# A change to a kernel

A Trainium2 kernel in Tile for eight cores. Each change is traced through the code before it is run; then its result is given, and at the end why.

## The inputs

From the reference program:

~~~python
kernel_name = 'mk_perceiver_d1_seqx_r8_bc90d6'
~~~

The reference program's inputs, by name, type and shape, before any split over the cores:

~~~text
x: bfloat16 [1, 128, 256]
ctx_1024: bfloat16 [1, 2048, 128]
L0_xattn_Wq: bfloat16 [256, 2048]
L0_xattn_Wk: bfloat16 [128, 2048]
L0_xattn_Wv: bfloat16 [128, 2048]
L0_xattn_Wo: bfloat16 [2048, 256]
L0_xattn_gq: bfloat16 [128]
L0_xattn_gk: bfloat16 [128]
L0_attn_gamma: bfloat16 [256]
L0_attn_beta: bfloat16 [256]
L0_attn_W_in: bfloat16 [1024, 256]
L0_attn_W_out: bfloat16 [256, 512]
L0_attn_dt: bfloat16 [512]
L0_ffn_router_w: bfloat16 [16, 256]
L0_ffn_expert_bias: bfloat16 [16]
L0_ffn_gate_proj: bfloat16 [16, 256, 224]
L0_ffn_up_proj: bfloat16 [16, 256, 224]
L0_ffn_down_proj: bfloat16 [16, 224, 256]
~~~

## The kernel

This version passes the check below.

~~~python
from concourse import bass, mybir
from concourse.masks import make_identity
AF = mybir.ActivationFunctionType
ALU = mybir.AluOpType
AX = mybir.AxisListType
BF = mybir.dt.bfloat16
F32 = mybir.dt.float32
CORES = ("core_a", "core_b", "hbm")
GROUPS = [list(range(8))]
EPS = 1e-5
GMAX = 5.0
SLOW_ENGINES = (mybir.EngineType.PE, mybir.EngineType.DVE, mybir.EngineType.Activation, mybir.EngineType.Pool)
def input_shard_spec():
    return {
        "L0_xattn_Wq": (None, CORES),
        "L0_xattn_Wk": (None, CORES),
        "L0_xattn_Wv": (None, CORES),
        "L0_xattn_Wo": (CORES, None),
        "L0_attn_W_in": (CORES, None),
        "L0_attn_W_out": (CORES, None),
        "L0_ffn_router_w": (CORES, None),
        "L0_ffn_expert_bias": (CORES,),
        "L0_ffn_gate_proj": (CORES, None, None),
        "L0_ffn_up_proj": (CORES, None, None),
        "L0_ffn_down_proj": (CORES, None, None),
    }
def kernel(tc, ins, outs):
    nc = tc.nc
    with tc.sbuf_pool(name="sb", bufs=1) as sb, tc.psum_pool(name="ps", bufs=1) as ps:
        with tc.manual_schedule(), nc.allow_non_contiguous_dma("short vectors, one element a partition"):
            body(tc, nc, ins, outs[0], sb, ps)
def body(tc, nc, ins, out, sb, ps):
    ins = {k: v[tuple(slice(None) for _ in v.shape)] for k, v in ins.items()}
    V, S, G, T = nc.vector, nc.scalar, nc.gpsimd, nc.tensor
    cnt = [0]
    BUFS = {"ks": 5, "ss": 1, "oT0": 1, "oT1": 1}
    def sbt(shape, dt, name):
        return sb.tile(shape, dt, name=name)
    def pst(shape, dt, tag):
        cnt[0] += 1
        return ps.tile(shape, dt, name=f"{tag}_{cnt[0]}", tag=tag, bufs=BUFS[tag])
    def flat(ap):
        return ap.rearrange("p a b -> p (a b)")
    S.preload_act_table_set("natural_log_exp_and_others")
    x_sb = sbt([128, 256], BF, "x_sb")
    ctx = [sbt([128, 4, 128], BF, f"ctx{g}") for g in range(4)]
    wq = sbt([128, 2, 256], BF, "wq")
    wk = sbt([128, 256], BF, "wk")
    wv = sbt([128, 256], BF, "wv")
    wo = sbt([128, 2, 256], BF, "wo")
    win = sbt([128, 256], BF, "win")
    wout = sbt([32, 512], BF, "wout")
    gp = sbt([128, 2, 2, 224], BF, "gp")
    up = sbt([128, 2, 2, 224], BF, "up")
    dp = sbt([112, 2, 2, 256], BF, "dp")
    rw = sbt([2, 256], BF, "rw")
    wt = sbt([128, 266], BF, "wt")
    gcol = sbt([128, 2], BF, "gcol")
    gam = sbt([128, 2], BF, "gam")
    bet = sbt([128, 2], BF, "bet")
    dtc = sbt([128, 4], BF, "dtc")
    ctx_v = ins["ctx_1024"][0].rearrange("(p n) c -> p n c", p=128)
    D = nc.sync.dma_start
    zer = sbt([128, 192], BF, "zer")
    V.memset(zer[:], 0.0)
    V.memset(wt[:, 256:266], 0.0)
    D(out=ctx[0][:], in_=ctx_v[:, 0:4, :])
    D(out=wk[:], in_=ins["L0_xattn_Wk"])
    D(out=ctx[1][:], in_=ctx_v[:, 4:8, :])
    D(out=x_sb[:], in_=ins["x"][0])
    D(out=wq[:], in_=ins["L0_xattn_Wq"].rearrange("(k p) n -> p k n", p=128))
    for g in range(2, 4):
        D(out=ctx[g][:], in_=ctx_v[:, 4 * g:4 * g + 4, :])
    D(out=wv[:], in_=ins["L0_xattn_Wv"])
    D(out=wo[:], in_=ins["L0_xattn_Wo"].rearrange("(h p) n -> p h n", p=128))
    D(out=dtc[:], in_=ins["L0_attn_dt"].rearrange("(c p) -> p c", p=128))
    D(out=win[:], in_=ins["L0_attn_W_in"])
    D(out=wout[:], in_=ins["L0_attn_W_out"])
    D(out=rw[:], in_=ins["L0_ffn_router_w"])
    D(out=wt[0:1, 260:262], in_=ins["L0_ffn_expert_bias"].unsqueeze(0))
    D(out=gam[:], in_=ins["L0_attn_gamma"].rearrange("(k p) -> p k", p=128))
    D(out=bet[:], in_=ins["L0_attn_beta"].rearrange("(k p) -> p k", p=128))
    for e in range(2):
        D(out=gp[:, e], in_=ins["L0_ffn_gate_proj"][e].rearrange("(k p) i -> p k i", p=128))
        D(out=up[:, e], in_=ins["L0_ffn_up_proj"][e].rearrange("(k p) i -> p k i", p=128))
        D(out=dp[:, e], in_=ins["L0_ffn_down_proj"][e].rearrange("(s p) d -> p s d", p=112))
    ident = sbt([128, 128], BF, "ident")
    make_identity(nc, ident[:])
    G.dma_start(out=gcol[:, 0:1], in_=ins["L0_xattn_gq"].unsqueeze(1))
    G.dma_start(out=gcol[:, 1:2], in_=ins["L0_xattn_gk"].unsqueeze(1))
    ss = pst([128, 512], F32, "ss")
    def warm(n, cols=190):
        for _ in range(n):
            T.matmul(ss[:, 320:320 + cols], lhsT=zer[:, 0:128], rhs=zer[:, 0:cols], start=True, stop=True, skip_group_check=True)
    warm(12, cols=192)
    eps_t = sbt([128, 1], F32, "eps_t")
    V.memset(eps_t[:], EPS)
    ek_t = sbt([128, 1], F32, "ek_t")
    V.memset(ek_t[:], 128.0 * EPS)
    eps2_t = sbt([128, 1], F32, "eps2_t")
    V.memset(eps2_t[:], EPS * EPS)
    one_bf = sbt([128, 128], BF, "one_bf")
    V.memset(one_bf[:], 1.0)
    w128 = sbt([128, 128], BF, "w128")
    V.memset(w128[:], 1.0 / 128.0)
    w256 = sbt([128, 128], BF, "w256")
    V.memset(w256[:], 1.0 / 256.0)
    sel = sbt([128, 16], BF, "sel")
    with nc.allow_low_precision("sums of one 1 and seven 0"):
        V.tensor_reduce(out=sel[:], in_=ident[:].rearrange("p (r t) -> p t r", t=16), axis=AX.X, op=ALU.add)
    def lnrs(out_ap, in_ap, name, scale=1.0, bias=None):
        tmp = sbt(list(out_ap.shape), F32, name)
        S.activation(tmp[:], in_ap, AF.Ln, scale=scale, **({} if bias is None else {"bias": bias}))
        S.activation(out_ap, tmp[:], AF.Exp, scale=-0.5)
    own = sbt([128, 8], BF, "own")
    with nc.allow_low_precision("sums of one 1 and zeros"):
        V.tensor_reduce(out=own[:], in_=ident[:].rearrange("p (r t) -> p r t", t=16), axis=AX.X, op=ALU.add)
    ctxT = [sbt([128, 4, 128], BF, f"ctxT{g}") for g in range(4)]
    sq = [sbt([128, 4, 128], BF, f"sq{u}") for u in range(8)]
    kb = [sbt([128, 512], BF, f"kb{u}") for u in range(8)]
    lk = sbt([128, 32], F32, "lk")
    rk = sbt([128, 32], F32, "rk")
    pT = sbt([128, 8, 512], BF, "pT")
    sc = sbt([128, 8, 512], F32, "sc")
    st = sbt([128, 6], F32, "st")
    mv = sbt([128, 2], F32, "mv")
    xc = sbt([128, 256], BF, "xc")
    wkT = sbt([128, 2, 128], BF, "wkT")
    xcT = sbt([128, 2, 128], BF, "xcT")
    tv = sbt([128, 1], F32, "tv")
    dg = sbt([128, 128], BF, "dg")
    gqk = sbt([128, 1], F32, "gqk")
    gqc = sbt([128, 1], F32, "gqc")
    psq = sbt([128, 2, 128], BF, "psq")
    pg = sbt([128, 2, 128], BF, "pg")
    rql = sbt([128, 2, 128], F32, "rql")
    rq = sbt([128, 2, 128], F32, "rq")
    qp = sbt([128, 2, 128], BF, "qp")
    x8 = sbt([128, 257], F32, "x8")
    rs = sbt([128, 2], F32, "rs")
    prs = sbt([128, 2], BF, "prs")
    nrs = sbt([128, 2], BF, "nrs")
    wvT = sbt([128, 2, 128], BF, "wvT")
    w2 = sbt([128, 2, 257], BF, "w2")
    rd = sbt([128, 2], F32, "rd")
    oTs = sbt([128, 2, 128], BF, "oTs")
    y0 = sbt([128, 257], F32, "y0")
    yb = sbt([128, 257], BF, "yb")
    wi_all = sbt([128, 8, 266], BF, "wi_all")
    wo_all = sbt([128, 4, 8, 32], BF, "wo_all")
    wts = sbt([128, 4, 32], BF, "wts")
    dminb = sbt([128, 1], BF, "dminb")
    dallb = sbt([1, 1], BF, "dallb")
    dmc = sbt([128, 1], F32, "dmc")
    edt = sbt([128, 4], F32, "edt")
    sdt = sbt([128, 1], F32, "sdt")
    sdtb = sbt([128, 1], BF, "sdtb")
    P = {}
    def op_bn(): V.bn_stats(st[:], x_sb[:])
    def op_agg(): V.bn_aggr(mv[:], st[:])
    def op_xc(): V.tensor_scalar(out=xc[:], in0=x_sb[:], scalar1=mv[:, 0:1], scalar2=None, op0=ALU.subtract)
    def pair_t(key, src):
        P[key] = pst([128, 2, 128], BF, "ks")
        for h in range(2):
            T.transpose(P[key][:, h, :], src[:, h * 128:(h + 1) * 128], ident[:])
    def op_xcT_t(): pair_t("xcT", xc)
    def op_xcT_e(): V.tensor_copy(out=xcT[:], in_=P["xcT"][:])
    def op_wkT_t(): pair_t("wkT", wk)
    def op_wkT_e(): V.tensor_copy(out=wkT[:], in_=P["wkT"][:])
    def op_pmm():
        P["p"] = pst([128, 2, 128], F32, "oT1")
        for h in range(2):
            for k in range(2):
                T.matmul(P["p"][:, h, :], lhsT=wq[:, k, h * 128:(h + 1) * 128], rhs=xcT[:, k, :], start=(k == 0), stop=(k == 1))
    def op_psq(): S.activation(psq[:], P["p"][:], AF.Square)
    def op_tv(): G.tensor_scalar(out=tv[:], in0=mv[:, 1:2], scalar1=EPS, scalar2=128.0 * EPS, op0=ALU.add, op1=ALU.mult)
    def op_dg(): G.tensor_scalar(out=dg[:], in0=ident[:], scalar1=tv[:], scalar2=None, op0=ALU.mult)
    def op_qs():
        P["qs"] = pst([128, 2, 128], F32, "oT0")
        T.matmul(P["qs"][:], lhsT=w128[:], rhs=psq[:], start=True, stop=False)
        T.matmul(P["qs"][:], lhsT=w128[:], rhs=dg[:].unsqueeze(1).to_broadcast([128, 2, 128]), start=False, stop=True)
    def op_rql(h): S.activation(rql[:, h], P["qs"][:, h], AF.Ln)
    def op_rqe(h): S.activation(rq[:, h], rql[:, h], AF.Exp, scale=-0.5)
    def op_gqk(): G.tensor_tensor(out=gqk[:], in0=gcol[:, 0:1], in1=gcol[:, 1:2], op=ALU.mult)
    def op_gcl(): G.tensor_scalar(out=gqc[:], in0=gqk[:], scalar1=GMAX, scalar2=-GMAX, op0=ALU.min, op1=ALU.max)
    def op_pg(): V.tensor_scalar(out=pg[:], in0=P["p"][:], scalar1=gqc[:], scalar2=None, op0=ALU.mult)
    def op_qr():
        P["qr"] = pst([128, 2, 128], F32, "oT1")
        for h in range(2):
            T.matmul(P["qr"][:, h, :], lhsT=wkT[:, h, :], rhs=pg[:, h, :], start=True, stop=True)
    def op_qp(h): V.tensor_tensor(out=qp[:, h], in0=P["qr"][:, h], in1=rq[:, h], op=ALU.mult)
    def op_tr(g):
        P["tr", g] = pst([128, 4, 128], BF, "ks")
        for n in range(4):
            T.transpose(P["tr", g][:, n, :], ctx[g][:, n, :], ident[:])
    def op_tre(g):
        if g in (1,):
            S.activation(ctxT[g][:], P["tr", g][:], AF.Copy)
        else:
            V.tensor_copy(out=ctxT[g][:], in_=P["tr", g][:])
    def op_k(u):
        h, g = divmod(u, 4)
        P["k", u] = pst([128, 512], F32, "ks")
        T.matmul(P["k", u][:], lhsT=wk[:, h * 128:(h + 1) * 128], rhs=flat(ctxT[g][:]), start=True, stop=True)
    def op_sq(u): S.activation(flat(sq[u][:]), P["k", u][:], AF.Square)
    def op_kc(u): V.tensor_copy(out=kb[u][:], in_=P["k", u][:])
    def op_kp(u): G.tensor_tensor(out=flat(sq[u][:]), in0=kb[u][:], in1=kb[u][:], op=ALU.mult)
    def op_ks(u):
        for n in range(4):
            T.matmul(ss[:, u * 4 + n:u * 4 + n + 1], lhsT=sq[u][:, n, :], rhs=one_bf[:, 0:1], start=True, stop=True, skip_group_check=True)
    def op_kl(a, b): S.activation(lk[:, 4 * a:4 * b], ss[:, 4 * a:4 * b], AF.Ln, bias=ek_t[:])
    def op_ke(a, b): S.activation(rk[:, 4 * a:4 * b], lk[:, 4 * a:4 * b], AF.Exp, scale=-0.5)
    def op_sc(u):
        h, g = divmod(u, 4)
        P["s", u] = pst([128, 4, 128], F32, "ks")
        for n in range(4):
            T.matmul(P["s", u][:, n, :], lhsT=ctxT[g][:, n, :], rhs=qp[:, h, :], start=True, stop=True)
    def op_ed(u):
        for n in range(4):
            S.activation(pT[:, u, n * 128:(n + 1) * 128], P["s", u][:, n, :], AF.Exp, scale=rk[:, 4 * u + n:4 * u + n + 1])
    def op_pm(u):
        V.tensor_tensor(
            out=sc[:, u, :].rearrange("p (n t) -> p n t", n=4), in0=P["s", u][:],
            in1=rk[:, 4 * u:4 * u + 4].unsqueeze(2).to_broadcast([128, 4, 128]), op=ALU.mult)
    def op_ex(a, b): S.activation(pT[:, a:b, :], sc[:, a:b, :], AF.Exp)
    def op_pv(u):
        h, g = divmod(u, 4)
        if g == 0:
            P["o", h] = pst([128, 512], F32, f"oT{h}")
        o = P["o", h]
        for n in range(4):
            first, last = g == 0 and n == 0, g == 3 and n == 3
            p = pT[:, u, n * 128:(n + 1) * 128]
            T.matmul(o[:, 0:128], lhsT=ctx[g][:, n, :], rhs=p, start=first, stop=last, skip_group_check=True)
            T.matmul(o[:, 128:129], lhsT=p, rhs=one_bf[:, 0:1], start=False, stop=last, skip_group_check=True)
    def op_wvT_t(): pair_t("wvT", wv)
    def op_wvT_e(): V.tensor_copy(out=wvT[:], in_=P["wvT"][:])
    def op_tree():
        prev, n = wo[:], 128
        while n:
            half = rs[:].unsqueeze(2) if n == 1 else sbt([128, 2, n], F32, f"wot{n}")[:]
            G.tensor_tensor(out=half, in0=prev[:, :, 0:n], in1=prev[:, :, n:2 * n], op=ALU.add)
            prev, n = half, n // 2
        G.tensor_scalar(out=prs[:], in0=rs[:], scalar1=1.0 / 256.0, scalar2=None, op0=ALU.mult)
        G.tensor_scalar(out=nrs[:], in0=rs[:], scalar1=-1.0 / 256.0, scalar2=None, op0=ALU.mult)
    def op_w2(h):
        P["w2", h] = pst([128, 257], F32, "ks")
        w = P["w2", h]
        T.matmul(w[:, 0:256], lhsT=wvT[:, h, :], rhs=wo[:, h, :], start=True, stop=False, skip_group_check=True)
        T.matmul(w[:, 0:256], lhsT=wvT[:, h, :], rhs=nrs[:, h:h + 1].to_broadcast([128, 256]), start=False, stop=True, skip_group_check=True)
        T.matmul(w[:, 256:257], lhsT=wvT[:, h, :], rhs=prs[:, h:h + 1], start=False, stop=True, skip_group_check=True)
    def op_w2e(h):
        if h == 0:
            S.activation(w2[:, h, :], P["w2", h][:], AF.Copy)
        else:
            V.tensor_copy(out=w2[:, h, :], in_=P["w2", h][:])
    def op_x8(): G.tensor_scalar(out=x8[:, 0:256], in0=x_sb[:], scalar1=mv[:, 0:1], scalar2=0.125, op0=ALU.subtract, op1=ALU.mult)
    def op_x8m(): G.tensor_scalar(out=x8[:, 256:257], in0=mv[:, 0:1], scalar1=0.125, scalar2=None, op0=ALU.mult)
    def op_rd(h): V.reciprocal(rd[:, h:h + 1], P["o", h][:, 128:129])
    def op_oTs(h): S.activation(oTs[:, h], P["o", h][:, 0:128], AF.Copy)
    def op_y(h):
        P["y", h] = pst([128, 257], F32, "ks")
        T.matmul(P["y", h][:], lhsT=oTs[:, h], rhs=w2[:, h, :], start=True, stop=True)
    def op_Y0(): V.scalar_tensor_tensor(out=y0[:], in0=P["y", 0][:], scalar=rd[:, 0:1], in1=x8[:], op0=ALU.mult, op1=ALU.add)
    def op_YB(): V.scalar_tensor_tensor(out=yb[:], in0=P["y", 1][:], scalar=rd[:, 1:2], in1=y0[:], op0=ALU.mult, op1=ALU.add)
    def op_wt_t():
        P["wt"] = pst([128, 260], BF, "ks")
        for k in range(2):
            T.transpose(P["wt"][:, k * 128:(k + 1) * 128], win[:, k * 128:(k + 1) * 128], ident[:])
            T.transpose(P["wt"][:, 256 + 2 * k:258 + 2 * k], rw[:, k * 128:(k + 1) * 128], ident[0:2, 0:2])
    def op_wt_e(): V.tensor_copy(out=wt[:, 0:260], in_=P["wt"][:])
    def op_wo_t():
        P["wo"] = pst([128, 4, 32], BF, "ks")
        for c in range(4):
            T.transpose(P["wo"][:, c, :], wout[:, c * 128:(c + 1) * 128], ident[0:32, 0:32])
    def op_wo_e(): S.activation(wts[:], P["wo"][:], AF.Copy)
    def op_wos():
        for c in range(4):
            T.matmul(ss[:, 56 + c:57 + c], lhsT=wout[:, c * 128:(c + 1) * 128], rhs=one_bf[0:32, 0:1], start=True, stop=True, skip_group_check=True)
    def op_wo_r(): V.tensor_copy(out=wt[:, 262:266], in_=ss[:, 56:60])
    def op_AG():
        with tc.collective(replica_groups=GROUPS, shared_outs=[wi_all[:], wo_all[:]], sems=1) as cc:
            inc = cc.remote_dma_broadcast_einops(wi_all[:], wt[:], remote_sem=cc.sems[0], repeat="R p f -> S p R f")
            inc += cc.remote_dma_broadcast_einops(wo_all[:], wts[:], remote_sem=cc.sems[0], repeat="R p c d -> S p c R d")
            cc.wait_inc(cc.sems[0], inc, acquire=[wi_all[:], wo_all[:]])
    nmb = sbt([128, 4, 128], BF, "nmb")
    pmw = sbt([128, 4], BF, "pmw")
    def op_wmean():
        a = wi_all[:, :, 262:266]
        for n in (4, 2, 1):
            t = sbt([128, n, 4], F32, f"wm{n}")
            G.tensor_tensor(out=t[:], in0=a[:, 0:n, :], in1=a[:, n:2 * n, :], op=ALU.add)
            a = t
        G.tensor_scalar(out=nmb[:], in0=a[:, 0, :].unsqueeze(2).to_broadcast([128, 4, 128]), scalar1=-1.0 / 256.0, scalar2=None, op0=ALU.mult)
        G.tensor_scalar(out=pmw[:], in0=a[:, 0, :], scalar1=1.0 / 256.0, scalar2=None, op0=ALU.mult)
    def op_dmin(): V.tensor_reduce(out=dminb[:], in_=dtc[:], axis=AX.X, op=ALU.min)
    def op_dmt():
        P["dm"] = pst([1, 128], BF, "ks")
        T.transpose(P["dm"][:], dminb[:], ident[:])
    def op_dall(): V.tensor_reduce(out=dallb[:], in_=P["dm"][:], axis=AX.X, op=ALU.min)
    def op_dmb(): T.matmul(ss[:, 40:41], lhsT=one_bf[0:1, :], rhs=dallb[:], start=True, stop=True, skip_group_check=True)
    def op_dmc(): V.tensor_copy(out=dmc[:], in_=ss[:, 40:41])
    def op_edt(): S.activation(edt[:], dtc[:], AF.Exp, scale=-1.0, bias=dmc[:], accum_out=sdt[:])
    def op_sdtb(): V.tensor_copy(out=sdtb[:], in_=sdt[:])
    ind = sbt([128, 1], BF, "ind")
    flag = sbt([1, 1], mybir.dt.int32, "flag")
    R = {}
    def op_ind(): G.tensor_tensor(out=ind[:], in0=gqk[:], in1=gqc[:], op=ALU.subtract)
    def op_fsum(): T.matmul(ss[0:1, 44:45], lhsT=ind[:], rhs=ind[:], start=True, stop=True, skip_group_check=True)
    def op_flag(): V.tensor_scalar(out=flag[:], in0=ss[0:1, 44:45], scalar1=0.0, scalar2=None, op0=ALU.is_gt)
    yr = sbt([128, 257], BF, "yr")
    def exchange_y(load=False):
        with tc.collective(replica_groups=GROUPS, shared_outs=[yr[:]], sems=1, stream="b") as cc:
            inc = cc.remote_dma_broadcast_einops(yr[:], yb[:], remote_sem=cc.sems[0], rearrange="R (S t) f -> S (R t) f")
            if load:
                R["over"] = nc.values_load(flag[0:1, 0:1], engines=SLOW_ENGINES, min_val=0, max_val=1)
            cc.wait_inc(cc.sems[0], inc, acquire=[yr[:]])
    def slow():
        w = ss[:, 64:320]
        wh = w.rearrange("p (h i) -> p h i", h=2)
        pgs = sbt([128, 256], BF, "pgs")
        qs = sbt([128, 256], BF, "qslow")
        scs = sbt([128, 16, 256], F32, "scs")
        pts = sbt([128, 16, 256], BF, "pts")
        mxb = sbt([128, 2, 128], BF, "mxb")
        mcol = sbt([128, 2], F32, "mcol")
        sums = sbt([128, 256], F32, "sums")
        sumb = sbt([128, 2, 256], BF, "sumb")
        of = sbt([128, 256], F32, "oslow")
        ob_ = sbt([128, 256], BF, "obslow")
        yst = sbt([128, 6], F32, "yst")
        ymv = sbt([128, 2], F32, "ymv")
        trp = ss[:, 64:192].bitcast(BF)
        def mm(out, lhsT, rhs, start=True, stop=True):
            T.matmul(out, lhsT=lhsT, rhs=rhs, start=start, stop=stop, skip_group_check=True)
        with tc.If(R["over"] != 0):
            for h in range(2):
                for k in range(2):
                    mm(wh[:, h], wq[:, k, h * 128:(h + 1) * 128], xcT[:, k, :], k == 0, k == 1)
            V.tensor_scalar(out=pgs[:], in0=w, scalar1=gqk[:], scalar2=None, op0=ALU.mult)
            for h in range(2):
                mm(wh[:, h], wkT[:, h, :], pgs[:, h * 128:(h + 1) * 128])
            V.tensor_tensor(out=qs[:], in0=w, in1=flat(rq[:]), op=ALU.mult)
            for n in range(16):
                mm(w, ctxT[n // 4][:, n % 4, :], qs[:])
                V.tensor_tensor(
                    out=scs[:, n].rearrange("p (h i) -> p h i", h=2), in0=wh,
                    in1=rk[:].rearrange("p (h n) -> p h n", h=2)[:, :, n:n + 1].to_broadcast([128, 2, 128]), op=ALU.mult)
            V.tensor_reduce(out=flat(mxb[:]), in_=scs[:].rearrange("p n c -> p c n"), axis=AX.X, op=ALU.max)
            for h in range(2):
                T.transpose(trp[:, h * 128:(h + 1) * 128], mxb[:, h], ident[:])
            V.tensor_reduce(out=mcol[:], in_=trp.rearrange("p (h j) -> p h j", h=2), axis=AX.X, op=ALU.max)
            V.tensor_tensor(out=mxb[:], in0=ident[:].unsqueeze(1).to_broadcast([128, 2, 128]),
                            in1=mcol[:].unsqueeze(2).to_broadcast([128, 2, 128]), op=ALU.mult)
            mm(w, one_bf[:], flat(mxb[:]))
            V.tensor_tensor(out=scs[:], in0=scs[:], in1=w.unsqueeze(1).to_broadcast([128, 16, 256]), op=ALU.subtract)
            S.activation(pts[:], scs[:], AF.Exp)
            for n in range(16):
                mm(w, ctx[n // 4][:, n % 4, :], pts[:, n], n == 0, n == 15)
            V.tensor_copy(out=of[:], in_=w)
            V.tensor_reduce(out=sums[:], in_=pts[:].rearrange("p n c -> p c n"), axis=AX.X, op=ALU.add)
            V.tensor_copy(out=sumb[:, 0], in_=sums[:])
            V.tensor_tensor(out=sumb[:, 1], in0=sums[:], in1=sumb[:, 0], op=ALU.subtract)
            for j in range(2):
                mm(w, one_bf[:], sumb[:, j], j == 0, j == 1)
            V.reciprocal(sums[:], w)
            V.tensor_tensor(out=ob_[:], in0=of[:], in1=sums[:], op=ALU.mult)
            for h in range(2):
                mm(wh[:, h], wv[:, h * 128:(h + 1) * 128], ob_[:, h * 128:(h + 1) * 128])
            V.tensor_copy(out=pgs[:], in_=w)
            for h in range(2):
                mm(w, pgs[:, h * 128:(h + 1) * 128], wo[:, h, :], h == 0, h == 1)
            V.bn_stats(yst[:], w)
            V.bn_aggr(ymv[:], yst[:])
            V.scalar_tensor_tensor(out=yb[:, 0:256], in0=w, scalar=ymv[:, 0:1], in1=x8[:, 0:256], op0=ALU.subtract, op1=ALU.add)
            V.tensor_tensor(out=yb[:, 256:257], in0=x8[:, 256:257], in1=ymv[:, 0:1], op=ALU.add)
            exchange_y()
    ops = {k[3:]: f for k, f in locals().items() if k.startswith("op_")}
    for name in """
        tr:0 wkT_t tre:0 tr:1 bn gqk k:0 wkT_e gcl tre:1 agg ind xc k:4 tv sq:0 x8 tr:3 sq:4 k:1 dg tre:3 ks:0
        xcT_t sq:1 tr:2 tree xcT_e k:3 kl:0:1 tre:2 k:7 sq:3 pmm dmin k:2 kc:7 psq wvT_t ks:3 sq:2 fsum ks:4
        pg qs k:6 ke:0:1 flag rql:0 wvT_e k:5 rql:1 kc:6 rqe:0 qr ks:2 sq:5 wos wt_t qp:0 wo_t rqe:1 ks:1 ks:5
        wt_e wo_e sc:0 qp:1 kp:7 kl:1:3 sc:1 kl:3:6 pm:0 ke:1:3 sc:2 ke:3:6 ed:1 sc:3 sc:5 pm:2 kp:6 sc:4 ks:7
        pm:3 ex:0:1 w2:0 sc:6 ex:2:3 pm:4 x8m ks:6 pv:0 kl:6:8 pm:5 ex:3:4 sc:7 pv:1 ke:6:8 wo_r pv:2 ex:4:6
        AG pm:6 pv:3 pm:7 w2:1 ex:6:7 pv:4 w2e:1 ex:7:8 pv:5 rd:0 pv:6 oTs:0 w2e:0 pv:7 y:0 oTs:1 Y0 y:1 rd:1
        YB
    """.split():
        base, *args = name.split(":")
        (warm if base == "warm" else ops[base])(*map(int, args))
    exchange_y(load=True)
    def bc(ap):
        return ap.unsqueeze(1).to_broadcast([128, 2, 16])
    def bk(ap):
        return ap.unsqueeze(2).to_broadcast([128, 2, 16])
    for name in ("dmt", "dall", "dmb", "dmc", "edt", "sdtb"):
        ops[name]()
    for c in range(8):
        for k in range(2):
            T.matmul(ss[:, 48 + c:49 + c], lhsT=wi_all[:, c, k * 128:(k + 1) * 128], rhs=bet[:, k:k + 1], start=(k == 0), stop=(k == 1), skip_group_check=True)
    pb = sbt([128, 8], F32, "pb")
    V.tensor_copy(out=pb[:], in_=ss[:, 48:56])
    slow()
    op_wmean()
    x1s = [pst([128, 2, 16], F32, "ks") for _ in range(2)]
    for t_ in x1s:
        for k in range(2):
            T.matmul(t_[:, k, :], lhsT=yr[:, k * 128:(k + 1) * 128], rhs=sel[:], start=True, stop=True)
    x1b_ps, x1_ps = x1s
    sq1 = sbt([128, 2, 16], BF, "sq1x")
    S.activation(sq1[:], x1b_ps[:], AF.Square)
    xg1 = sbt([128, 2, 16], BF, "xg1")
    V.tensor_tensor(out=xg1[:], in0=x1_ps[:], in1=bk(gam[:]), op=ALU.mult)
    dsum = pst([128, 1], F32, "oT0")
    T.matmul(dsum[:], lhsT=one_bf[:], rhs=sdtb[:], start=True, stop=True)
    rdt = sbt([128, 1], F32, "rdt")
    V.reciprocal(rdt[:], dsum[:])
    dtw = sbt([128, 4], F32, "dtw")
    V.tensor_scalar(out=dtw[:], in0=edt[:], scalar1=rdt[:], scalar2=None, op0=ALU.mult)
    v_ps = pst([128, 16], F32, "oT1")
    for k in range(2):
        T.matmul(v_ps[:], lhsT=w256[:], rhs=sq1[:, k], start=(k == 0), stop=(k == 1))
    p_ps = pst([128, 8, 16], F32, "ks")
    for c in range(8):
        for k in range(2):
            T.matmul(p_ps[:, c, :], lhsT=wi_all[:, c, k * 128:(k + 1) * 128], rhs=xg1[:, k, :], start=(k == 0), stop=(k == 1))
    ra = sbt([128, 16], F32, "ra")
    lnrs(ra[:], v_ps[:], "ral", scale=1.0 + EPS, bias=eps2_t[:])
    ro = sbt([128, 16], F32, "ro")
    lnrs(ro[:], v_ps[:], "rol", bias=eps_t[:])
    pr = sbt([128, 8, 16], F32, "pr")
    V.tensor_tensor(out=pr[:], in0=p_ps[:], in1=ra[:].unsqueeze(1).to_broadcast([128, 8, 16]), op=ALU.mult)
    pp = sbt([128, 8, 16], F32, "pp")
    V.tensor_tensor(out=pp[:], in0=pr[:], in1=pb[:].unsqueeze(2).to_broadcast([128, 8, 16]), op=ALU.add)
    cl = sbt([128, 2, 64], F32, "cl")
    V.tensor_scalar(out=flat(cl[:]), in0=flat(pp[:]), scalar1=15.0, scalar2=-15.0, op0=ALU.min, op1=ALU.max)
    zg = sbt([128, 64], F32, "zg")
    V.tensor_tensor(out=zg[:], in0=flat(pp[:, 0:4, :]), in1=cl[:, 1, :], op=ALU.mult)
    zd = sbt([128, 4, 16], F32, "zd")
    V.tensor_tensor(out=zd[:], in0=zg[:].rearrange("p (c t) -> p c t", c=4), in1=dtw[:].unsqueeze(2).to_broadcast([128, 4, 16]), op=ALU.mult)
    eu = sbt([128, 128], F32, "eu")
    S.activation(eu[:], flat(cl[:]), AF.Exp, scale=-1.0)
    lu = sbt([128, 2, 64], F32, "lu")
    S.activation(flat(lu[:]), eu[:], AF.Ln, bias=1.0)
    xa = sbt([128, 2, 16], F32, "xa")
    V.scalar_tensor_tensor(out=xa[:], in0=bc(ro[:]), scalar=1.0, in1=x1_ps[:], op0=ALU.add, op1=ALU.mult)
    ls = sbt([128, 64], F32, "ls")
    V.tensor_tensor(out=ls[:], in0=lu[:, 0, :], in1=lu[:, 1, :], op=ALU.add)
    sg = sbt([128, 64], F32, "sg")
    S.activation(sg[:], ls[:], AF.Exp, scale=-1.0)
    hm = sbt([128, 4, 16], BF, "hm")
    V.tensor_tensor(out=flat(hm[:]), in0=flat(zd[:]), in1=sg[:], op=ALU.mult)
    warm(16)
    mo_ps = pst([128, 2, 16], F32, "ks")
    for c in range(4):
        T.matmul(mo_ps[:], lhsT=nmb[:, c, :], rhs=hm[:, c, :].unsqueeze(1).to_broadcast([128, 2, 16]), start=(c == 0), stop=False, skip_group_check=True)
    for k in range(2):
        for c in range(4):
            T.matmul(mo_ps[:, k, :], lhsT=flat(wo_all[:, c, 4 * k:4 * k + 4, :]), rhs=hm[:, c, :], start=False, stop=(c == 3), skip_group_check=True)
    x2 = sbt([128, 2, 16], F32, "x2")
    V.tensor_tensor(out=x2[:], in0=mo_ps[:], in1=xa[:], op=ALU.add)
    sq2 = sbt([128, 2, 16], BF, "sq2x")
    S.activation(sq2[:], x2[:], AF.Square)
    warm(3)
    m_ps = pst([128, 16], F32, "oT0")
    for k in range(2):
        T.matmul(m_ps[:], lhsT=w256[:], rhs=sq2[:, k], start=(k == 0), stop=(k == 1))
    r3 = sbt([128, 16], F32, "r3")
    lnrs(r3[:], m_ps[:], "r3l", bias=eps_t[:])
    S.preload_act_table_set("silu_and_others")
    x3n = sbt([128, 2, 16], BF, "x3n")
    V.tensor_tensor(out=x3n[:], in0=x2[:], in1=bc(r3[:]), op=ALU.mult)
    x3r = sbt([128, 2, 8, 16], BF, "x3r")
    for k in range(2):
        V.tensor_copy(out=x3r[:, k], in_=x3n[:, k].unsqueeze(1).to_broadcast([128, 8, 16]))
    x3 = sbt([128, 2, 128], BF, "x3")
    with tc.collective(replica_groups=GROUPS, shared_outs=[x3[:]], sems=1) as cc:
        inc = cc.remote_dma_broadcast_einops(
            x3[:].rearrange("p k (r t) -> p k r t", r=8), x3n[:], remote_sem=cc.sems[0], repeat="R p k t -> S p k R t")
        cc.wait_inc(cc.sems[0], inc, acquire=[x3[:]])
    warm(7)
    lg_ps = pst([128, 16], F32, "ks")
    T.matmul(lg_ps[:].rearrange("p (r e) -> p r e", r=8), lhsT=one_bf[0:1, :], rhs=wi_all[0:1, :, 260:262], start=True, stop=False)
    for k in range(2):
        T.matmul(lg_ps[:].rearrange("p (r e) -> p r e", r=8), lhsT=x3r[:, k].rearrange("p r t -> p (r t)"),
                 rhs=wi_all[:, :, 256 + 2 * k:258 + 2 * k], start=False, stop=(k == 1))
    warm(3)
    m8 = sbt([128, 8], F32, "m8")
    V.max(m8[:], lg_ps[:])
    dl = sbt([128, 16], F32, "dl")
    V.tensor_scalar(out=dl[:], in0=lg_ps[:], scalar1=m8[:, 0:1], scalar2=None, op0=ALU.subtract)
    th = sbt([128, 16], F32, "th")
    S.activation(th[:], dl[:], AF.Tanh, scale=0.5)
    mk = sbt([128, 16], F32, "mk")
    V.tensor_scalar(out=mk[:], in0=lg_ps[:], scalar1=m8[:, 3:4], scalar2=None, op0=ALU.is_ge)
    x2h = sbt([128, 2, 2, 16], BF, "x2h")
    V.tensor_copy(out=x2h[:, 0], in_=x2[:])
    V.tensor_tensor(out=x2h[:, 1], in0=x2[:], in1=x2h[:, 0], op=ALU.subtract)
    n16 = sbt([128, 16], F32, "n16")
    V.tensor_scalar(out=n16[:], in0=th[:], scalar1=-1.0, scalar2=1.0, op0=ALU.mult, op1=ALU.add)
    i16 = sbt([128, 16], F32, "i16")
    V.reciprocal(i16[:], n16[:])
    o_ps = [pst([128, 256], F32, "oT0"), pst([128, 128], F32, "oT1"), pst([128, 128], F32, "ks")]
    g_ps = [pst([112, 2, 128], F32, "ks"), pst([112, 2, 128], F32, "ks")]
    u_ps = [pst([112, 2, 128], F32, "ks"), pst([112, 2, 128], F32, "ks")]
    def proj(dst, w, e):
        for s in range(2):
            for k in range(2):
                T.matmul(dst[:, s, :], lhsT=w[:, e, k, s * 112:(s + 1) * 112], rhs=x3[:, k, :], start=(k == 0), stop=(k == 1))
    proj(g_ps[0], gp, 0)
    proj(g_ps[1], gp, 1)
    proj(u_ps[0], up, 0)
    proj(u_ps[1], up, 1)
    sl = [sbt([112, 2, 128], F32, f"sl{e}") for e in range(2)]
    ac = [sbt([112, 2, 128], BF, f"ac{e}") for e in range(2)]
    fo = sbt([128, 512], BF, "fo")
    for e in range(2):
        S.activation(sl[e][:], g_ps[e][:], AF.Silu)
    for e in range(2):
        V.tensor_tensor(out=ac[e][:], in0=u_ps[e][:], in1=sl[e][:], op=ALU.mult)
    mi = sbt([128, 16], F32, "mi")
    V.tensor_tensor(out=mi[:], in0=mk[:], in1=i16[:], op=ALU.mult)
    e16 = sbt([128, 16], F32, "e16")
    d4 = sbt([128, 1], F32, "d4")
    V.scalar_tensor_tensor(out=e16[:], in0=th[:], scalar=1.0, in1=mi[:], op0=ALU.add, op1=ALU.mult, accum_out=d4[:])
    for e, lo, hi, o in ((0, 0, 256, o_ps[0]), (1, 0, 128, o_ps[1]), (1, 128, 256, o_ps[2])):
        for j in range(2):
            T.matmul(o[:], lhsT=ac[e][:, j, :], rhs=dp[:, e, j, lo:hi], start=(j == 0), stop=(j == 1))
    S.activation(fo[:, 0:256], o_ps[0][:], AF.Copy)
    V.tensor_copy(out=fo[:, 256:384], in_=o_ps[1][:])
    S.activation(fo[:, 384:512], o_ps[2][:], AF.Copy)
    fr = sbt([128, 512], BF, "fr")
    with tc.collective(replica_groups=GROUPS, shared_outs=[fr[:]], sems=1, stream="b") as cc:
        inc = cc.remote_dma_broadcast_einops(fr[:], fo[:], remote_sem=cc.sems[0], rearrange="R (S t) f -> S (R t) f")
        cc.wait_inc(cc.sems[0], inc, acquire=[fr[:]])
    rd4 = sbt([128, 1], F32, "rd4")
    V.reciprocal(rd4[:], d4[:])
    eo = sbt([128, 8, 2], F32, "eo")
    V.tensor_tensor(out=eo[:], in0=e16[:].rearrange("p (r e) -> p r e", r=8), in1=own[:].unsqueeze(2).to_broadcast([128, 8, 2]), op=ALU.mult)
    eown = sbt([128, 2], F32, "eown")
    V.tensor_reduce(out=eown[:], in_=eo[:].rearrange("p r e -> p e r"), axis=AX.X, op=ALU.add)
    selw = [sbt([128, 16], BF, f"selw{e}") for e in range(2)]
    for e in range(2):
        V.tensor_scalar(out=selw[e][:], in0=sel[:], scalar1=eown[:, e:e + 1], scalar2=rd4[:], op0=ALU.mult, op1=ALU.mult)
    fin = [pst([16, 128], F32, "ks") for _ in range(2)]
    for k in range(2):
        for j in range(2):
            T.matmul(fin[k][:], lhsT=x2h[:, j, k, :], rhs=ident[:], start=(j == 0), stop=False)
        T.matmul(fin[k][:], lhsT=sel[:], rhs=yr[:, 256:257].to_broadcast([128, 128]), start=False, stop=False)
        for c in range(4):
            T.matmul(fin[k][:], lhsT=hm[:, c, :], rhs=pmw[:, c:c + 1].to_broadcast([128, 128]), start=False, stop=False)
    ob = sbt([16, 256], BF, "ob")
    for k in range(2):
        for e in range(2):
            T.matmul(fin[k][:], lhsT=selw[e][:], rhs=fr[:, e * 256 + k * 128:e * 256 + k * 128 + 128], start=False, stop=(e == 1))
    V.tensor_copy(out=ob[:, 0:128], in_=fin[0][:])
    S.activation(ob[:, 128:256], fin[1][:], AF.Copy)
    og = sbt([16, 8, 256], BF, "og")
    with tc.collective(replica_groups=GROUPS, shared_outs=[og[:]], sems=1) as cc:
        inc = cc.remote_dma_broadcast_einops(og[:], ob[:], remote_sem=cc.sems[0], repeat="R p f -> S p R f")
        cc.wait_inc(cc.sems[0], inc, acquire=[og[:]])
    D(out=out[0].rearrange("(r t) f -> t r f", r=8), in_=og[:])
~~~

## The check

Each version is built for the chip and then run in the instruction-level simulator with its race detector on. The run must end, and the outputs must be finite and agree with the reference within bounds. A version can fail by a data race, a semaphore race, a deadlock, NaN or inf, wrong values, a read of memory that it has not written, or a refusal by the build. The simulator fills memory that was never written with NaN and refuses most reads of bytes that still belong to an earlier tile. Tile gives a tile its slot at its first write; tiles of one tag take their slots in the order in which the code first writes them, while other ready work may be reordered; a deadlock over slots is found when the kernel is built.

## Change 1, to the kernel above

~~~diff
--- before.py
+++ after.py
@@ -382,8 +382,8 @@
         pg qs k:6 ke:0:1 flag rql:0 wvT_e k:5 rql:1 kc:6 rqe:0 qr ks:2 sq:5 wos wt_t qp:0 wo_t rqe:1 ks:1 ks:5
         wt_e wo_e sc:0 qp:1 kp:7 kl:1:3 sc:1 kl:3:6 pm:0 ke:1:3 sc:2 ke:3:6 ed:1 sc:3 sc:5 pm:2 kp:6 sc:4 ks:7
         pm:3 ex:0:1 w2:0 sc:6 ex:2:3 pm:4 x8m ks:6 pv:0 kl:6:8 pm:5 ex:3:4 sc:7 pv:1 ke:6:8 wo_r pv:2 ex:4:6
-        AG pm:6 pv:3 pm:7 w2:1 ex:6:7 pv:4 w2e:1 ex:7:8 pv:5 rd:0 pv:6 oTs:0 w2e:0 pv:7 y:0 oTs:1 Y0 y:1 rd:1
-        YB
+        AG pm:6 pv:3 pm:7 w2:1 dmt ex:6:7 pv:4 w2e:1 ex:7:8 pv:5 rd:0 dall pv:6 oTs:0 w2e:0 pv:7 dmb y:0 oTs:1
+        dmc edt Y0 y:1 rd:1 YB sdtb
     """.split():
         base, *args = name.split(":")
         (warm if base == "warm" else ops[base])(*map(int, args))
@@ -392,13 +392,17 @@
         return ap.unsqueeze(1).to_broadcast([128, 2, 16])
     def bk(ap):
         return ap.unsqueeze(2).to_broadcast([128, 2, 16])
-    for name in ("dmt", "dall", "dmb", "dmc", "edt", "sdtb"):
-        ops[name]()
     for c in range(8):
         for k in range(2):
             T.matmul(ss[:, 48 + c:49 + c], lhsT=wi_all[:, c, k * 128:(k + 1) * 128], rhs=bet[:, k:k + 1], start=(k == 0), stop=(k == 1), skip_group_check=True)
     pb = sbt([128, 8], F32, "pb")
     V.tensor_copy(out=pb[:], in_=ss[:, 48:56])
+    dsum = pst([128, 1], F32, "ks")
+    T.matmul(dsum[:], lhsT=one_bf[:], rhs=sdtb[:], start=True, stop=True)
+    rdt = sbt([128, 1], F32, "rdt")
+    V.reciprocal(rdt[:], dsum[:])
+    dtw = sbt([128, 4], F32, "dtw")
+    V.tensor_scalar(out=dtw[:], in0=edt[:], scalar1=rdt[:], scalar2=None, op0=ALU.mult)
     slow()
     op_wmean()
     x1s = [pst([128, 2, 16], F32, "ks") for _ in range(2)]
@@ -410,12 +414,6 @@
     S.activation(sq1[:], x1b_ps[:], AF.Square)
     xg1 = sbt([128, 2, 16], BF, "xg1")
     V.tensor_tensor(out=xg1[:], in0=x1_ps[:], in1=bk(gam[:]), op=ALU.mult)
-    dsum = pst([128, 1], F32, "oT0")
-    T.matmul(dsum[:], lhsT=one_bf[:], rhs=sdtb[:], start=True, stop=True)
-    rdt = sbt([128, 1], F32, "rdt")
-    V.reciprocal(rdt[:], dsum[:])
-    dtw = sbt([128, 4], F32, "dtw")
-    V.tensor_scalar(out=dtw[:], in0=edt[:], scalar1=rdt[:], scalar2=None, op0=ALU.mult)
     v_ps = pst([128, 16], F32, "oT1")
     for k in range(2):
         T.matmul(v_ps[:], lhsT=w256[:], rhs=sq1[:, k], start=(k == 0), stop=(k == 1))
~~~

### Trace

1. The diff, hunk by hunk.
 - Op list: `dmt` goes between `w2:1` and `ex:6:7`, `dall` after `rd:0`, `dmb` after `pv:7`, `dmc edt` after `oTs:1`, `sdtb` after `YB`. Touched: tag `ks`, `ss` column 40, and `dminb, dallb, dmc, edt, sdt, sdtb`.
 - The loop calling those six ops after `exchange_y(load=True)` is removed.
 - `dsum`, `rdt`, `dtw` move before `slow()`; `dsum` changes from tag `oT0` to `ks`.
 - The old `dsum`/`rdt`/`dtw` lines are removed.

2. Names and writers. `ops` collects every `op_` function, so all six names resolve without arguments. `dminb` is written by `dmin`, early in the same list, from `dtc`, which a DMA fills. `dmt` writes `P["dm"]`, `dall` reads it and writes `dallb`, `dmb` writes `ss[:, 40:41]`, `dmc` copies it, `edt` uses it as bias and writes `edt` and `sdt`, and `sdtb` casts. Text order keeps every writer before its reader, and `dsum` follows `sdtb`. `rdt` and `dtw` are each created once, and `zd` reads `dtw` later. No unwritten byte is read.

3. Does the extra `ks` tile in the middle lock the five slots? First writes near there: sc:5, sc:4, w2:0, sc:6, sc:7, w2:1, dm, y:0, y:1, dsum, x1s[0], x1s[1]. Taken strictly five apart, `dm` follows sc:4, released by `pm:4`, which precedes it in the list. y:0 follows w2:0, released by `w2e:0`, which y:0 needs anyway. y:1 follows sc:6 (`pm:6`), dsum follows sc:7 (`pm:7`), x1s[0] follows w2:1 (`w2e:1`), x1s[1] follows dm (`dall`). If any free slot is taken instead, the live set at `dmt` is at most w2:0, sc:6, sc:7, w2:1 and dm, which is five. Each release sits earlier in the code than its claimant.

4. Could the queues form a cycle? TensorE: `dmt, pv:4..pv:7, dmb, y:0, y:1`. VectorE: `pm:7, w2e:1, rd:0, dall, dmc, Y0, rd:1, YB, sdtb`. ScalarE: `ex:6:7, ex:7:8, oTs:0, w2e:0, oTs:1, edt`. `dmb` waits for `dall`, which waits for `dmt` and for `rd:0`, whose sum ended at `pv:3`. `dmc` waits for `dmb`; `edt` waits for `dmc`. `Y0` waits for y:0, which waits for `oTs:0` and `w2e:0`, both ahead of `edt` on ScalarE. Every edge points backward in the list, so no cycle exists.

5. Does `start=True` of `dmb` harm a group in the `ss` bank? The Trainium skill's PSUM page says the first matmul clears the bank's bits, not its data. The users of `ss` are single-matmul results: `ks`, `fsum`, `wos`. The `bet` pairs come later and each pair is consecutive. Columns 0:32 were read by `kl:6:8`, and 56:60 by `wo_r`, before `dmb`. Accumulations open around `dmt`, those of `pv`, live in `oT0` and `oT1`, which are other banks. w2:1 has its own bank and its matmuls precede `dmt`.

6. Engines sharing a bank: `dmc` reads `ss` between `dmb` and the `bet` matmuls. Both conflicts lie within one tracked tile, where Tile orders same-bank accesses of two engines. The removed block carried no explicit wait, so none is lost.

7. `dsum` as `ks`: fp32 [128,1], bf16 operands as before. Its matmul and two VectorE reads finish ahead of `slow()`'s block, in plain code order; `slow()` touches neither its bank nor `edt`. In tag `oT0`, `m_ps` now directly follows `P["o",0]`, released by `rd:0` and `oTs:0`. Later `ks` writes: p_ps after y:0, mo_ps after y:1, lg_ps after dsum, g_ps[0] after x1s[0], g_ps[1] after x1s[1] (released by `xa`), u_ps[0] after p_ps, u_ps[1] after mo_ps, o_ps[2] after lg_ps, fin[0] after g_ps[0], fin[1] after g_ps[1]. All releases precede.

8. Values: `edt` uses the same `dmc` and `dtc`, only earlier, and Exp is in the preloaded set with Ln. The exchange sends `yb` alone, and its flag is written far earlier, so the moved ops do not alter it.

9. Weighing: the riskiest new access is `dmt` claiming a fifth-in-line `ks` slot while `w2:0` and `w2:1` stay live; `pm:4`, ahead of it in the list, closes that. The forecast is a pass.

Verdict before the run: it passes the check (chance of passing: 93 in 100).

### Result

The version passed the check.

## Why change 1 passed

A near version read memory that it had not written, or went out of bounds:

~~~text
concourse.bass_interp.WorkerFailure: Worker process crashed during simulation: 1 (exit code 1), 2 (exit code 1), 3 (exit code 1), 4 (exit code 1), 5 (exit code 1), 6 (exit code 1), 7 (exit code 1), 8 (exit code 1)
Worker 1 raised RuntimeError: Attempt to read data for sbuf tensor dmc_237 (id: 83) accessed memory that's uninitialized
(The other workers' errors are in this exception's `raised`, and on stderr.)
~~~

From that version to this one:

~~~diff
--- before.py
+++ after.py
@@ -384,5 +384,5 @@
         pm:3 ex:0:1 w2:0 sc:6 ex:2:3 pm:4 x8m ks:6 pv:0 kl:6:8 pm:5 ex:3:4 sc:7 pv:1 ke:6:8 wo_r pv:2 ex:4:6
         AG pm:6 pv:3 pm:7 w2:1 dmt ex:6:7 pv:4 w2e:1 ex:7:8 pv:5 rd:0 dall pv:6 oTs:0 w2e:0 pv:7 dmb y:0 oTs:1
-        edt dmc Y0 y:1 rd:1 YB sdtb
+        dmc edt Y0 y:1 rd:1 YB sdtb
     """.split():
         base, *args = name.split(":")
@@ -400,4 +400,8 @@
     dsum = pst([128, 1], F32, "ks")
     T.matmul(dsum[:], lhsT=one_bf[:], rhs=sdtb[:], start=True, stop=True)
+    rdt = sbt([128, 1], F32, "rdt")
+    V.reciprocal(rdt[:], dsum[:])
+    dtw = sbt([128, 4], F32, "dtw")
+    V.tensor_scalar(out=dtw[:], in0=edt[:], scalar1=rdt[:], scalar2=None, op0=ALU.mult)
     slow()
     op_wmean()
@@ -411,8 +415,4 @@
     xg1 = sbt([128, 2, 16], BF, "xg1")
     V.tensor_tensor(out=xg1[:], in0=x1_ps[:], in1=bk(gam[:]), op=ALU.mult)
-    rdt = sbt([128, 1], F32, "rdt")
-    V.reciprocal(rdt[:], dsum[:])
-    dtw = sbt([128, 4], F32, "dtw")
-    V.tensor_scalar(out=dtw[:], in0=edt[:], scalar1=rdt[:], scalar2=None, op0=ALU.mult)
     v_ps = pst([128, 16], F32, "oT1")
     for k in range(2):
~~~

The easiest place to break this change is inside the op list, where `dmc` and `edt` now stand among other work. `op_edt` passes `bias=dmc[:]`, and `op_dmc` is the only writer of `dmc`. The list runs its ops in printed order, so `dmc edt Y0` puts the writer first. The near version has `edt dmc Y0`, and its run stopped with "sbuf tensor dmc_237" accessing memory that is "uninitialized". The rule comes from the check and the message: a read that the code places before any write finds unwritten bytes, and the later write does not count. The near version also kept `rdt` and `dtw` after `slow()`, still behind the `dsum` matmul and ahead of `zd`; the message does not point there.

The rest of the chain keeps the same order: `dmin`, `dmt`, `dall`, `dmb`, `dmc`, `edt`, `sdtb`, then `dsum`, `rdt`, `dtw`.

The other risk is the `ks` tag with its five slots. Taken five apart, the tile of `dmt` follows `sc:4`, whose reader `pm:4` is earlier in the list. The tile of `y:0` follows `w2:0`, freed by `w2e:0`, and `x1s[1]` follows the `dmt` tile, freed by `dall`. No claimant stands ahead of its release.

On a chip. No chip run of this version is shown, and a pass in the simulator leaves that open.

The trace in hindsight. The forecast was right. Step 2 decided it with "Text order keeps every writer before its reader", which covers `dmc` before `edt`; the near version's message confirms that this order is what matters. Step 3 closes the slot risk, and its successions recount correctly.

Step 5 is false in "Columns 0:32 were read by `kl:6:8`": that call reads 24:32, and the earlier `kl` calls read the rest. Its list of users of `ss`, "`ks`, `fsum`, `wos`", omits `warm` and `slow`, and `slow` has groups of up to 16 matmuls; those come after `dmb`.

Step 7 is false in "two VectorE reads" of `dsum`: only the reciprocal reads it, and `dtw` reads `rdt`.

The pass settles the doubt over a cycle in the `ks` slots in this build.

To carry over. When a chain of small ops is spread through an ordered op list, check each operand, bias and scalar pointers included, for a writer earlier in the list, then recount the slot successions of any pool tag that gains a tile.
